# A change to a kernel

A Trainium2 kernel in Tile for eight cores. Each change is traced through the code before it is run; then its result is given, and at the end why.

## The inputs

From the reference program:

~~~python
kernel_name = 'mk_conv_preact_d2_conv_nchw128_449385'
~~~

The reference program's inputs, by name, type and shape, before any split over the cores:

~~~text
x: bfloat16 [4, 128, 64, 160]
L0_conv_w1: bfloat16 [128, 128]
L0_conv_b1: bfloat16 [128]
L0_conv_g1: bfloat16 [128]
L0_conv_be1: bfloat16 [128]
L0_conv_m1: bfloat16 [128]
L0_conv_v1: bfloat16 [128]
L0_conv_off_w: bfloat16 [27, 256, 3, 3]
L0_conv_off_b: bfloat16 [27]
L0_conv_dcn_w: bfloat16 [128, 128, 3, 3]
L0_conv_dcn_b: bfloat16 [128]
L0_conv_g2: bfloat16 [128]
L0_conv_be2: bfloat16 [128]
L0_conv_m2: bfloat16 [128]
L0_conv_v2: bfloat16 [128]
L1_conv_kernel_td: bfloat16 [128, 1, 9, 128]
L1_conv_kernel_dt: bfloat16 [128, 1, 9, 128]
L1_conv_kernel_lr: bfloat16 [128, 1, 9, 128]
L1_conv_kernel_rl: bfloat16 [128, 1, 9, 128]
~~~

## The kernel

This version passes the check below.

~~~python
from contextlib import ExitStack
import numpy as np
import ml_dtypes
from concourse import bass, mybir
from concourse.libnrt import (
    TRN2_NUM_CORES_PER_NODE,
    PhysicalAddress,
    get_dma_mask_from_physical,
    logical_to_physical_core_id,
)
from concourse.masks import make_identity
C, H, W = 128, 64, 160
HH = 32
BF = mybir.dt.bfloat16
F32 = mybir.dt.float32
ALU = mybir.AluOpType
ACTF = mybir.ActivationFunctionType
POOL = mybir.EngineType.Pool
ENGS = {mybir.EngineType.PE, mybir.EngineType.DVE, mybir.EngineType.Activation, POOL, mybir.EngineType.SP}
WY, WX = 4, 6
SY, SX = 10, 12
NWR, NWC = 9, 27
CHUNKS = ((88, 160), (32, 88), (0, 32))
GROUPS = ((0, 2), (2, 5), (5, 9))
HP, WP = 38, 164
F = 36 * WP
def input_shard_spec():
    return {"x": (("core_a", "core_b"), None, None, None)}
def slot_x(t):
    return 12 * t
def slot_y(t):
    return 10 * t
def tables():
    ex = np.zeros((128, 128), np.float32)
    ey = np.zeros((128, 128), np.float32)
    em = np.zeros((128, 128), np.float32)
    cst = np.zeros((128, 3), np.float32)
    for t in range(9):
        ky, kx = t // 3 - 1, t % 3 - 1
        for s in range(SX):
            p = slot_x(t) + s
            for j in range(4):
                ex[32 * j + 2 * t + 1, p] = 1
            ex[27 + kx + 1, p] = 1
            cst[p, 0] = 3 - s
        for s in range(SY):
            p = slot_y(t) + s
            for j in range(4):
                ey[32 * j + 2 * t, p] = 1
                em[32 * j + 18 + t, p] = 1
            ey[32 + 27 + ky + 1, p] = 1
            cst[p, 1] = 3 - s
    for c in range(18):
        for j in range(4):
            ex[32 * j + c, 108 + c] = 1
        cst[108 + c, 2] = 1
    pat = np.zeros((128, 2, 2, W), np.float32)
    for d in range(3):
        for par in range(2):
            for r in range(2):
                pat[27 + d, par, r] = (np.arange(W) + d) % 6
                pat[32 + 27 + d, par, r] = (2 * par + r + d) % 4
    grp = np.zeros((128, 128), np.float32)
    for g in range(32):
        grp[4 * g:4 * g + 4, 4 * g:4 * g + 4] = 0.25
    msk = np.zeros((256, 2), np.float32)
    msk[:128, 1] = 1
    msk[128:, 0] = 1
    tb = np.concatenate([ex, ey, em, pat.reshape(128, -1)], 1).astype(ml_dtypes.bfloat16)
    return tb, np.concatenate([grp, cst], 1), msk
def arms(tc):
    for arm in tc.SwitchCoreId([POOL], n=4 * TRN2_NUM_CORES_PER_NODE):
        lg = arm.logical
        base = lg - lg % 8
        phys = [logical_to_physical_core_id(base + r, arm.node_id_4 & 1, trn_type="TRN2") for r in range(8)]
        yield lg % 8, arm.pa.phys, phys
def transfer(ps, pd, taken, n, src, dst, sem):
    free = get_dma_mask_from_physical(ps, pd) & ~taken
    mine = [e for e in range(16) if free >> e & 1][:n]
    assert len(mine) == n
    mask = sum(1 << e for e in mine)
    pa = PhysicalAddress.from_phys(pd)
    return mask, bass.RemoteDMATransfer(
        dma_engine_mask=mask, srcs=[src],
        dsts=[bass.Dst(dst, rid=pa.rid, pnc=pa.pnc, write_sem=sem)], alu_op=bass.HOSTGEN_ALU_COPY)
def gn_scale(nc, pool, psp, ab, grp, mhalf, eps, tag):
    ps = psp.tile([128, 2], F32, name="gnps" + tag)
    nc.tensor.matmul(ps[:], grp, ab[:], start=True, stop=True)
    m = pool.tile([128, 2], F32, name="gnm" + tag)
    nc.vector.tensor_scalar(m[:], ps[:], 1.0, None, ALU.mult)
    v = pool.tile([128, 1], F32, name="gnv" + tag)
    nc.vector.scalar_tensor_tensor(out=v[:], in0=m[:, 0:1], scalar=m[:, 0:1], in1=m[:, 1:2], op0=ALU.mult, op1=ALU.subtract)
    e = pool.tile([128, 1], F32, name="gne" + tag)
    nc.vector.tensor_scalar(e[:], v[:], -1.0, eps, ALU.mult, ALU.add)
    r = pool.tile([128, 1], F32, name="gnr" + tag)
    nc.gpsimd.tensor_tensor(r[:], e[:], mhalf[:], ALU.pow)
    nb = pool.tile([128, 1], F32, name="gnb" + tag)
    nc.vector.scalar_tensor_tensor(out=nb[:], in0=m[:, 0:1], scalar=-1.0, in1=r[:], op0=ALU.mult, op1=ALU.mult)
    return r, nb
def bn_fold(nc, pool, raw, tag, mhalf):
    e = pool.tile([128, 1], F32, name="bne" + tag)
    nc.vector.tensor_scalar(e[:], raw[:, 3:4], 1.0, 1e-5, ALU.mult, ALU.add)
    r = pool.tile([128, 1], F32, name="bnr" + tag)
    nc.gpsimd.tensor_tensor(r[:], e[:], mhalf[:], ALU.pow)
    d = pool.tile([128, 1], F32, name="bnd" + tag)
    nc.vector.tensor_tensor(d[:], raw[:, 4:5], raw[:, 2:3], ALU.subtract)
    yield
    inv = pool.tile([128, 1], F32, name="bni" + tag)
    nc.vector.tensor_tensor(inv[:], r[:], raw[:, 0:1], ALU.mult)
    bias = pool.tile([128, 1], F32, name="bnb" + tag)
    nc.vector.scalar_tensor_tensor(out=bias[:], in0=d[:], scalar=inv[:], in1=raw[:, 1:2], op0=ALU.mult, op1=ALU.add)
    yield inv, bias
def kernel(tc, ins, outs):
    nc = tc.nc
    x, out = ins["x"], outs[0]
    with ExitStack() as whole:
        keep = whole.enter_context(tc.sbuf_pool(name="keep", bufs=1))
        xr = keep.tile([128, H + 10, W], BF, name="xr")
        for a, b in ((0, 8), (8, 16), (16, 32), (32, 48), (48, 64)):
            nc.sync.dma_start(out=xr[:, 4 + a:4 + b, :], in_=x[0, :, a:b, :])
        grp = keep.tile([128, 131], F32, name="grp")
        ident = keep.tile([128, 128], BF, name="ident")
        mhalf = keep.tile([128, 1], F32, name="mhalf")
        st2 = keep.tile([128, 16, 6], F32, name="st2")
        warm = keep.tile([128, 1], F32, name="warm")
        mvs = keep.tile([128, 2], F32, name="mvs")
        mvo = keep.tile([128, 2], F32, name="mvo")
        dummy = keep.tile([128, 1], BF, name="dummy")
        nc.vector.memset(warm[:], 0.0)
        nc.scalar.activation(warm[:], warm[:], ACTF.Sigmoid)
        nc.gpsimd.memset(mhalf[:], -0.5)
        make_identity(nc, ident[:])
        l1 = ExitStack()
        with tc.sbuf_pool(name="l0", bufs=1) as pool, tc.tile_pool(name="hatd", bufs=1, space=bass.MemoryType.DRAM) as dram:
            K = conv_state(tc, ins, pool, dram, xr, st2, grp, ident, mhalf)
            with tc.sbuf_pool(name="smp", bufs=2) as sp:
                smp = Sampler(nc, sp, K, K["xf"])
                prepare(tc, ins, K, smp.sbt[0])
                tcc = whole.enter_context(ExitStack())
                cc = tcc.enter_context(tc.collective(replica_groups=[list(range(8))], shared_outs=[xr[:], mvs[:], dummy[:]], sems=2))
                passed = cc.remote_sem_update_broadcast(cc.sems[1]).ins
                offsets(tc, K, smp)
                conv_out(tc, ins, K, smp)
            far_offsets(tc, K)
            nc.vector.bn_aggr(out=mvo[:], in_=st2[:].rearrange("p a b -> p (a b)"))
            nc.vector.scalar_tensor_tensor(out=mvo[:, 1:2], in0=mvo[:, 0:1], scalar=mvo[:, 0:1], in1=mvo[:, 1:2], op0=ALU.mult, op1=ALU.add)
            for rank, ps, phys in arms(tc):
                h = rank % 2
                half = xr[:, 4 + 32 * h:36 + 32 * h, :]
                m1, t1 = transfer(ps, phys[rank ^ 1], 0, 1, mvo[:], mvs[:], cc.sems[0].sem)
                m2, t2 = transfer(ps, phys[rank ^ 1], m1, 15, half, half, cc.sems[0].sem)
                cc.remote_dma_fused([t2, t1])
            cell = l1.enter_context(tc.sbuf_pool(name="l1", bufs=1, side="right"))
            z = cell.tile([128, W, H + 8], BF, name="z")
            wk = {n: cell.tile([128, 9, 128], BF, name="wk" + n) for n in ("td", "dt", "lr", "rl")}
            with tc.sbuf_pool(name="yp", bufs=1) as yp:
                y = yp.tile([128, H, W + 8], BF, name="y")
                with tc.psum_pool(name="l1g", bufs=2) as pg:
                    for i, n in enumerate(wk):
                        raw = K["xn"][:].rearrange("p a b -> p (a b)")[:, 1152 * i:1152 * i + 1152].rearrange("p (k c) -> p k c", k=9)
                        for a in (0, 5):
                            b = min(9, a + 5)
                            p = pg.tile([128, 5, 128], BF, name="ptk")
                            for k in range(a, b):
                                nc.tensor.transpose(p[:, k - a, :], raw[:, k, :], ident[:])
                            nc.scalar.copy(wk[n][:, a:b, :], p[:, 0:b - a, :])
                    nc.gpsimd.memset(y[:, :, 0:4], 0.0)
                    nc.gpsimd.memset(y[:, :, 164:168], 0.0)
                    nc.gpsimd.memset(z[:, :, 0:4], 0.0)
                    nc.gpsimd.memset(z[:, :, 68:72], 0.0)
                    cc.wait_inc(cc.sems[0], 16, acquire=[xr[:], mvs[:]])
                    cc.wait_inc(cc.sems[1], passed.remote_sem_inc(), acquire=[dummy[:]])
                    tcc.close()
                    ab = cell.tile([128, 2], F32, name="ab2")
                    nc.vector.tensor_scalar(ab[:], mvs[:], 0.5, None, ALU.mult)
                    nc.vector.scalar_tensor_tensor(out=ab[:], in0=mvo[:], scalar=0.5, in1=ab[:], op0=ALU.mult, op1=ALU.add)
                    rs, nb = gn_scale(nc, cell, pg, ab, grp[:, 0:128], mhalf, 1e-5, "2")
                sweep_rows(tc, xr[:, 4:68, :], y, z, wk, rs, nb)
        sweep_columns(tc, out, xr[:, 4:68, :], z, wk, ident)
        l1.close()
def conv_state(tc, ins, pool, dram, xr, st2, grp, ident, mhalf):
    nc = tc.nc
    K = dict(x=ins["x"], half=nc.partition_id() % 2, pool=pool, xr=xr, st2=st2, grp=grp, ident=ident, mhalf=mhalf)
    K["hxd"] = [dram.tile([SX, b - a, 9, 4 * WP], BF, name=f"hxd{j}") for j, (a, b) in enumerate(GROUPS)]
    K["hyd"] = [dram.tile([SY, b - a, 9, 4 * WP], BF, name=f"hyd{j}") for j, (a, b) in enumerate(GROUPS)]
    K["woff"] = pool.tile([128, 18, 32], BF, name="woff")
    K["wd"] = pool.tile([128, 9, 128], BF, name="wd")
    K["w1"] = pool.tile([128, 128], BF, name="w1")
    K["xf"] = pool.tile([128, 42, 168], BF, name="xf")
    K["xn"] = pool.tile([128, 34, W], BF, name="xn")
    K["ff"] = pool.tile([128, 34, 162], BF, name="ff")
    K["bias"] = {n: pool.tile([128, 1], F32, name="bias" + n) for n in ("ex", "ey", "em")}
    K["bt"] = pool.tile([128, 1], F32, name="bt")
    K["b1"] = pool.tile([128, 1], F32, name="b1")
    K["tbt"] = pool.tile([128, 1024], BF, name="tbt")
    K["tb"] = {n: K["tbt"][:, 128 * i:128 * i + 128] for i, n in enumerate(("ex", "ey", "em"))}
    K["mk"] = pool.tile([128, 2], F32, name="mk")
    K["nvi"] = pool.tile([1, 2], mybir.dt.int32, name="nvi")
    K["nvf"] = pool.tile([1, 2], F32, name="nvf")
    K["mx"] = pool.tile([128, 2 * W], BF, name="mx")
    return K
def prepare(tc, ins, K, dwt):
    nc = tc.nc
    x, xr, grp, ident, mhalf, half = (K[n] for n in ("x", "xr", "grp", "ident", "mhalf", "half"))
    xf, xn, ff, mk, tbt, tb, bias, pool = (K[n] for n in ("xf", "xn", "ff", "mk", "tbt", "tb", "bias", "pool"))
    tbh, fth, msk = tables()
    cst = grp[:, 128:131]
    dw = K["dw"] = dwt[:].rearrange("p a b -> p (a b)")[:, 0:1152].rearrange("p (c k) -> p c k", k=9)
    def slabs(i):
        a, b = ((0, 8), (8, 16), (16, 29), (29, 42))[i]
        rs, nb = K["rs"], K["nb"]
        a2, b2 = max(0, a - 4), min(34, b - 4)
        nc.scalar.activation(xn[:, a2:b2, :], xr[:, bass.ds(half * 32 + 3 + a2, b2 - a2), :], ACTF.Identity, bias=nb[:], scale=rs[:])
        nc.vector.tensor_scalar(xf[:, a:b, 4:164], xr[:, bass.ds(half * 32 + a, b - a), ::-1], rs[:], nb[:], ALU.mult, ALU.add)
        if i == 0:
            nc.vector.tensor_scalar(xf[:, 0:4, 4:164], xf[:, 0:4, 4:164], mk[:, 0:1], None, ALU.mult)
    with (
        tc.sbuf_pool(name="prep", bufs=1) as prep,
        tc.psum_pool(name="preps", bufs=1) as pps,
        tc.manual_schedule(engines=ENGS),
    ):
        ow = prep.tile([32, 256, 9], BF, name="ow")
        w1r = prep.tile([128, 128], BF, name="w1r")
        ob = prep.tile([27, 1], BF, name="ob")
        raw = prep.tile([128, 10], BF, name="bnraw")
        names = ("g1", "be1", "m1", "v1", "b1", "g2", "be2", "m2", "v2", "dcn_b")
        for i in range(5):
            nc.gpsimd.dma_start(out=raw[:, i:i + 1], in_=ins["L0_conv_" + names[i]][:].unsqueeze(1))
        nc.gpsimd.memset(ow[:], 0.0)
        nc.gpsimd.dma_start(out=ob[:], in_=ins["L0_conv_off_b"][:].unsqueeze(1))
        nc.gpsimd.dma_start(out=mk[:], in_=nc.inline_tensor(msk, name="t_msk")[bass.ds(half * 128, 128), :])
        nc.gpsimd.memset(xr[:, 0:4, :], 0.0)
        nc.gpsimd.memset(xr[:, 68:74, :], 0.0)
        nc.gpsimd.memset(xf[:, :, 0:4], 0.0)
        nc.gpsimd.memset(xf[:, :, 164:168], 0.0)
        nc.gpsimd.memset(K["mx"][96:128, :], 0.0)
        nc.sync.dma_start(out=ow[0:27], in_=ins["L0_conv_off_w"].rearrange("o c a b -> o c (a b)"))
        nc.sync.dma_start(out=w1r[:], in_=ins["L0_conv_w1"][:, :])
        nc.sync.dma_start(out=grp[:], in_=nc.inline_tensor(fth, name="t_grp")[:, :])
        nc.sync.dma_start(out=tbt[:], in_=nc.inline_tensor(tbh, name="t_tb")[:, :])
        nc.sync.dma_start(out=dw, in_=ins["L0_conv_dcn_w"].rearrange("o c a b -> o c (a b)"))
        for i in range(5, 10):
            nc.sync.dma_start(out=raw[:, i:i + 1], in_=ins["L0_conv_" + names[i]][:].unsqueeze(1))
        xv = xr[:, 4:68, :].rearrange("p h w -> p (h w)")
        st = prep.tile([128, 13, 6], F32, name="st")
        acc = prep.tile([128, 2, 2], F32, name="acc")
        junk = ff[:].rearrange("p a b -> p (a b)")
        for n, i in enumerate([0, 1, 2, 3, 4, 10, 11, 12, 13, 14, 15, 16, 17]):
            nc.vector.bn_stats(out=st[:, n, :], in_=xv[:, 512 * i:512 * i + 512])
            if n == 8:
                fold1 = bn_fold(nc, pool, raw[:, 0:5], "1", mhalf)
                next(fold1)
            if n == 11:
                inv1, c1 = next(fold1)
                nc.vector.tensor_copy(K["b1"][:], c1[:])
        for k, (a, b) in enumerate(((5, 10), (18, 20))):
            nc.scalar.activation(junk[:, 0:512 * (b - a)], xv[:, 512 * a:512 * b], ACTF.Identity, accum_out=acc[:, k, 0:1])
            nc.scalar.activation(junk[:, 0:512 * (b - a)], xv[:, 512 * a:512 * b], ACTF.Square, accum_out=acc[:, k, 1:2])
        mv = prep.tile([128, 2], F32, name="mv")
        nc.vector.bn_aggr(out=mv[:], in_=st[:].rearrange("p a b -> p (a b)"))
        ab = prep.tile([128, 2], F32, name="ab")
        nc.vector.scalar_tensor_tensor(out=mv[:, 1:2], in0=mv[:, 0:1], scalar=mv[:, 0:1], in1=mv[:, 1:2], op0=ALU.mult, op1=ALU.add)
        nc.vector.tensor_tensor(acc[:, 0, :], acc[:, 0, :], acc[:, 1, :], ALU.add)
        nc.vector.tensor_scalar(acc[:, 0, :], acc[:, 0, :], 1.0 / 10240, None, ALU.mult)
        nc.vector.scalar_tensor_tensor(out=ab[:], in0=mv[:], scalar=0.65, in1=acc[:, 0, :], op0=ALU.mult, op1=ALU.add)
        pt = pps.tile([128, 18, 32], BF, name="pt")
        for hf in range(2):
            for k in range(9):
                nc.tensor.transpose(pt[:, hf * 9 + k, :], ow[:, 128 * hf:128 * hf + 128, k], ident[0:32, 0:32])
        rs, nb = gn_scale(nc, pool, pps, ab, grp[:, 0:128], mhalf, 1e-5, "1")
        K.update(rs=rs, nb=nb)
        nc.gpsimd.memset(ff[:, :, 0:1], 0.0)
        nc.gpsimd.memset(ff[:, :, 161:162], 0.0)
        nc.scalar.activation(w1r[:], w1r[:], ACTF.Identity, scale=inv1[:])
        p2 = pps.tile([128, 128], BF, name="ptv")
        nc.tensor.transpose(p2[:], w1r[:], ident[:])
        nc.scalar.copy(K["w1"][:], p2[:])
        nc.scalar.copy(K["woff"][:], pt[:])
        slabs(0)
        pb = pps.tile([128, 3], F32, name="pb")
        for i, n in enumerate(("ex", "ey", "em")):
            nc.tensor.matmul(pb[:, i:i + 1], tb[n][0:27, :], ob[:], start=True, stop=True, skip_group_check=True)
        nc.vector.tensor_tensor(bias["ex"][:], pb[:, 0:1], cst[:, 0:1], ALU.add)
        nc.vector.tensor_tensor(bias["ey"][:], pb[:, 1:2], cst[:, 1:2], ALU.add)
        nc.vector.tensor_copy(bias["em"][:], pb[:, 2:3])
        fold2 = bn_fold(nc, pool, raw[:, 5:10], "2", mhalf)
        next(fold2)
        slabs(1)
        slabs(2)
        slabs(3)
        inv2, c2 = next(fold2)
        nc.vector.tensor_copy(K["bt"][:], c2[:])
        nc.vector.tensor_scalar(dw, dw, inv2[:], None, ALU.mult)
        nc.vector.tensor_scalar(xf[:, 36:42, 4:164], xf[:, 36:42, 4:164], mk[:, 1:2], None, ALU.mult)
def offset_conv(nc, K, po, g):
    m = 0
    for hf in range(2):
        for k in range(9):
            ky, kx = k // 3 - 1, k % 3 - 1
            j = m % 4
            if hf == 0:
                rhs = K["xf"][:, 2 * g + 4 + ky:2 * g + 6 + ky, 4 + kx:164 + kx]
            else:
                rhs = K["ff"][:, 2 * g + 1 + ky:2 * g + 3 + ky, 1 + kx:161 + kx]
            nc.tensor.matmul(po[32 * j:32 * j + 32], K["woff"][:, hf * 9 + k, :], rhs, start=m < 4, stop=m >= 14, skip_group_check=True)
            m += 1
def pattern(K, g):
    return K["tbt"][:, 384 + (g % 2) * 2 * W:384 + (g % 2 + 1) * 2 * W].rearrange("p (r w) -> p r w", r=2)
def offsets(tc, K, smp):
    nc = tc.nc
    xn, ff, mk, b1, w1, mx, bias = (K[n] for n in ("xn", "ff", "mk", "b1", "w1", "mx", "bias"))
    with (
        tc.sbuf_pool(name="hat", bufs=1) as hp,
        tc.sbuf_pool(name="offp", bufs=3) as op,
        tc.psum_pool(name="offps", bufs=2) as ops,
    ):
        hx, hy = hat_planes(nc, hp)
        off = {}
        def feat(g):
            p = ops.tile([128, 2, W], F32, name="pm")
            nc.tensor.matmul(p[:], w1[:], xn[:, 2 * g:2 * g + 2, :], start=True, stop=True)
            if g % 2:
                nc.scalar.activation(ff[:, 2 * g:2 * g + 2, 1:161], p[:], ACTF.Identity, bias=b1[:])
            else:
                nc.vector.tensor_scalar(ff[:, 2 * g:2 * g + 2, 1:161], p[:], b1[:], None, ALU.add)
            if g == 0:
                nc.vector.tensor_scalar(ff[:, 0:1, 1:161], ff[:, 0:1, 1:161], mk[:, 0:1], None, ALU.mult)
            if g == 16:
                nc.vector.tensor_scalar(ff[:, 33:34, 1:161], ff[:, 33:34, 1:161], mk[:, 1:2], None, ALU.mult)
        def conv(g):
            po = ops.tile([128, 2, W], F32, name="po")
            offset_conv(nc, K, po, g)
            off[g] = op.tile([128, 2, W], BF, name="o27", bufs=4)
            nc.vector.tensor_tensor(off[g][:], po[:], pattern(K, g), ALU.add)
        with tc.manual_schedule(engines=ENGS):
            for g in range(3):
                feat(g)
            for i in range(9):
                if i < 8:
                    conv(2 * i)
                    conv(2 * i + 1)
                    for g in (2 * i + 3, 2 * i + 4):
                        if g < 17:
                            feat(g)
                if i == 4:
                    for a, b in ((0, 8), (8, 9)):
                        p = ops.tile([128, b - a, 128], BF, name="po")
                        for k in range(a, b):
                            nc.tensor.transpose(p[:, k - a, :], K["dw"][:, :, k], K["ident"][:])
                        nc.scalar.copy(K["wd"][:, a:b, :], p[:])
                if i == 8:
                    smp.product(0, 0)
                    smp.product(0, 1)
                if i:
                    for g in (2 * i - 2, 2 * i - 1):
                        ax = hats(nc, op, ops, K, [off[g]], g, bias["ex"], bias["ey"], hx, hy)
                        nc.vector.tensor_tensor(mx[96:128, :], mx[96:128, :], ax[96:128].rearrange("p a b -> p (a b)"), ALU.max)
                if i == 8:
                    smp.spread(2)
                if i in (2, 5, 8):
                    store_hats(nc, K, hx, hy, i // 3)
                if i == 2:
                    smp.spread(0)
                    smp.spread(1)
                    smp.window_copy(0)
            smp.product(0, 2)
            for _ in smp.transposes(0, ops, "po", nc.scalar.copy):
                pass
def conv_out(tc, ins, K, smp):
    nc = tc.nc
    xr, st2, ff, bt, ident, half = (K[n] for n in ("xr", "st2", "ff", "bt", "ident", "half"))
    with (
        tc.sbuf_pool(name="smp2", bufs=3) as sp2,
        tc.psum_pool(name="psx", bufs=2) as psx,
        tc.psum_pool(name="pss", bufs=4) as pss,
        tc.psum_pool(name="psw", bufs=2) as psw,
    ):
        def finish(g, p):
            nc.tensor.matmul(p[:], ident[:], ff[:, 2 * g + 1:2 * g + 3, 1:161], start=False, stop=True, skip_group_check=True)
            o = sp2.tile([128, 2, W], BF, name="orl")
            nc.scalar.activation(o[:], p[:], ACTF.Relu, bias=bt[:])
            rows = xr[:, bass.ds(half * 32 + 4 + 2 * g, 2), :]
            nc.gpsimd.tensor_tensor(rows, o[:], rows, ALU.add)
            return lambda: nc.vector.bn_stats(out=st2[:, g, :], in_=rows.rearrange("p a b -> p (a b)"))
        def rings():
            m1 = sp2.tile([128, 1], F32, name="m1")
            nc.vector.tensor_reduce(m1[96:128], K["mx"][96:128, :], mybir.AxisListType.X, ALU.max)
            m2 = sp2.tile([128, 1], BF, name="m2")
            nc.vector.tensor_tensor(m2[96:128], m1[96:128], K["grp"][96:128, 130:131], ALU.mult)
            pq = psw.tile([128, 2, W], F32, name="pw")
            pf = pq[0:1, 0, 0:32]
            nc.tensor.matmul(pf, m2[96:128, :], ident[96:128, 96:128], start=True, stop=True)
            m3 = sp2.tile([1, 2], F32, name="m3")
            nc.vector.tensor_reduce(m3[:, 0:1], pf, mybir.AxisListType.X, ALU.max)
            nc.vector.tensor_scalar(m3[:, 1:2], m3[:, 0:1], 0.1, 1.2, ALU.mult, ALU.add)
            nc.vector.tensor_scalar(m3[:, 1:2], m3[:, 1:2], 14.0, None, ALU.min)
            nc.vector.scalar_tensor_tensor(out=m3[:, 1:2], in0=m3[:, 0:1], scalar=3.0, in1=m3[:, 1:2], op0=ALU.is_ge, op1=ALU.mult)
            nc.vector.tensor_copy(K["nvi"][:, 0:1], m3[:, 1:2])
            nc.vector.tensor_scalar(m3[:, 0:1], m3[:, 1:2], 7.0, None, ALU.min)
            nc.vector.tensor_copy(K["nvi"][:, 1:2], m3[:, 0:1])
            nc.vector.tensor_copy(K["nvf"][:], K["nvi"][:])
        def weights():
            raw = K["xn"][:].rearrange("p a b -> p (a b)")
            for i, n in enumerate(("td", "dt", "lr", "rl")):
                nc.sync.dma_start(out=raw[:, 1152 * i:1152 * i + 1152].rearrange("p (k c) -> p k c", k=9), in_=ins["L1_conv_kernel_" + n][:, 0, :, :])
        with tc.manual_schedule(engines=ENGS):
            smp.run({1: rings, 7: weights}, sp2, psx, pss, psw, finish)
def far_offsets(tc, K):
    nc = tc.nc
    x, half, xr, st2, nvi = K["x"], K["half"], K["xr"], K["st2"], K["nvi"]
    n = nc.values_load(nvi[0:1, 0:1], min_val=0, max_val=14)
    ny = nc.values_load(nvi[0:1, 1:2], min_val=0, max_val=7)
    PR, PC = 216, 504
    with tc.If(n > 0):
        with tc.tile_pool(name="fbd", bufs=1, space=bass.MemoryType.DRAM) as dp, tc.sbuf_pool(name="fb", bufs=1) as fb:
            xpad = dp.tile([128, PR, PC], BF, name="xpad")
            acc = fb.tile([128, HH, W], F32, name="acc")
            xs = fb.tile([128, 42, 168], BF, name="xs")
            zero = fb.tile([128, 2, W], BF, name="zero")
            one = fb.tile([1, 128], F32, name="one")
            vb = fb.tile([128, 2], F32, name="vb")
            fx0 = fb.tile([128, 1], F32, name="fx0")
            fx = fb.tile([128, 1], F32, name="fx")
            fy = fb.tile([128, 1], F32, name="fy")
            nc.vector.memset(acc[:], 0.0)
            nc.vector.memset(zero[:], 0.0)
            nc.vector.memset(one[:], 1.0)
            with tc.sbuf_pool(name="fbz", bufs=1) as zp, tc.psum_pool(name="fbp", bufs=1) as pp:
                zt = zp.tile([128, 8, PC], BF, name="zt")
                nc.vector.memset(zt[:], 0.0)
                for r in range(0, PR, 8):
                    nc.sync.dma_start(out=xpad[:, r:r + 8, :], in_=zt[:])
                xa = zp.tile([128, H, W], BF, name="xa")
                xq = zp.tile([128, H, W], BF, name="xq")
                nc.sync.dma_start(out=xa[:], in_=x[0])
                nc.vector.tensor_scalar(xq[:], xa[:, :, ::-1], K["rs"][:], K["nb"][:], ALU.mult, ALU.add)
                nc.sync.dma_start(out=xpad[:, 74:74 + H, 172:172 + W], in_=xq[:])
                p = pp.tile([128, 2], F32, name="vbp")
                nc.tensor.matmul(p[:], one[:], K["nvf"][:], start=True, stop=True)
                nc.vector.tensor_copy(vb[:], p[:])
            nc.vector.scalar_tensor_tensor(out=fx0[:], in0=vb[:, 0:1], scalar=12.0, in1=K["bias"]["ex"][:], op0=ALU.mult, op1=ALU.add)
            nc.vector.scalar_tensor_tensor(out=fy[:], in0=vb[:, 1:2], scalar=10.0, in1=K["bias"]["ey"][:], op0=ALU.mult, op1=ALU.add)
            with tc.For_i(0, 2 * ny + 1, 1) as ia:
                nc.vector.tensor_copy(fx[:], fx0[:])
                with tc.For_i(0, 2 * n + 1, 1) as ib:
                    r0 = nc.s_assert_within(half * 32 + 70 + ia * 10 - ny * 10, 0, PR - 42)
                    c0 = nc.s_assert_within(168 + ib * 12 - n * 12, 0, PC - 168)
                    nc.sync.dma_start(out=xs[:], in_=xpad[:, bass.ds(r0, 42), bass.ds(c0, 168)])
                    with (
                        tc.sbuf_pool(name="fbh", bufs=1) as hp,
                        tc.sbuf_pool(name="fbo", bufs=2) as op,
                        tc.psum_pool(name="fbops", bufs=2) as ops,
                    ):
                        hx, hy = hat_planes(nc, hp)
                        for g in range(16):
                            po = ops.tile([128, 2, W], F32, name="po")
                            offset_conv(nc, K, po, g)
                            of = op.tile([128, 2, W], F32, name="of")
                            nc.vector.tensor_tensor(of[:], po[:], pattern(K, g), ALU.add)
                            hi = op.tile([128, 2, W], BF, name="hi")
                            nc.vector.tensor_copy(hi[:], of[:])
                            lo = op.tile([128, 2, W], BF, name="lo")
                            nc.vector.tensor_tensor(lo[:], of[:], hi[:], ALU.subtract)
                            hats(nc, op, ops, K, [hi, lo], g, fx, fy, hx, hy)
                        for j in range(len(GROUPS)):
                            store_hats(nc, K, hx, hy, j)
                    with (
                        tc.sbuf_pool(name="fbs", bufs=1) as sp,
                        tc.sbuf_pool(name="fbs2", bufs=1) as sp2,
                        tc.psum_pool(name="fbx", bufs=2) as psx,
                        tc.psum_pool(name="fbss", bufs=4) as pss,
                        tc.psum_pool(name="fbw", bufs=2) as psw,
                    ):
                        def finish(g, p):
                            nc.tensor.matmul(p[:], K["ident"][:], zero[:], start=False, stop=True, skip_group_check=True)
                            nc.vector.tensor_tensor(acc[:, 2 * g:2 * g + 2, :], acc[:, 2 * g:2 * g + 2, :], p[:], ALU.add)
                            return lambda: None
                        smp = Sampler(nc, sp, K, xs, lean=True)
                        smp.window_copy(0)
                        for _ in smp.transposes(0, psx):
                            pass
                        smp.spread(0)
                        smp.product(0)
                        smp.run({}, sp2, psx, pss, psw, finish)
                    nc.vector.tensor_scalar(fx[:], fx[:], -12.0, None, ALU.add)
                nc.vector.tensor_scalar(fy[:], fy[:], -10.0, None, ALU.add)
            own = xr[:, bass.ds(half * 32 + 4, 32), :]
            nc.sync.dma_start(out=own, in_=x[0, :, bass.ds(half * 32, 32), :])
            nc.vector.tensor_tensor(acc[:], acc[:], K["ff"][:, 1:33, 1:161], ALU.add)
            nc.scalar.activation(acc[:], acc[:], ACTF.Relu, bias=K["bt"][:])
            nc.vector.tensor_tensor(own, own, acc[:], ALU.add)
            for g in range(16):
                rows = xr[:, bass.ds(half * 32 + 4 + 2 * g, 2), :]
                nc.vector.bn_stats(out=st2[:, g, :], in_=rows.rearrange("p a b -> p (a b)"))
def hat_planes(nc, hp):
    hx = hp.tile([128, HP * WP + 8], BF, name="hx")
    hy = hp.tile([128, HP * WP + 8], BF, name="hy")
    for h in (hx, hy):
        v = h[:, 2 * WP:34 * WP].rearrange("p (r c) -> p r c", c=WP)
        nc.gpsimd.memset(h[:, 0:2 * WP], 0.0)
        nc.gpsimd.memset(h[:, 34 * WP:HP * WP + 8], 0.0)
        nc.gpsimd.memset(v[:, :, 0:2], 0.0)
        nc.gpsimd.memset(v[:, :, 162:164], 0.0)
    return hx, hy
def hats(nc, op, ops, K, o27, g, bx, by, hx, hy):
    def expand(p, n):
        for i, o in enumerate(o27):
            nc.tensor.matmul(p[:], K["tb"][n], o[:], start=i == 0, stop=i + 1 == len(o27))
    hv = [h[:, (2 * g + 2) * WP:(2 * g + 4) * WP].rearrange("p (r c) -> p r c", c=WP)[:, :, 2:162] for h in (hx, hy)]
    px = ops.tile([128, 2, W], F32, name="px")
    expand(px, "ex")
    ax = op.tile([128, 2, W], BF, name="ax")
    nc.scalar.activation(ax[:], px[:], ACTF.Abs, bias=bx[:])
    py = ops.tile([128, 2, W], F32, name="py")
    expand(py, "ey")
    ay = op.tile([128, 2, W], BF, name="ay")
    nc.scalar.activation(ay[:], py[:], ACTF.Abs, bias=by[:])
    pm = ops.tile([128, 2, W], F32, name="pm")
    expand(pm, "em")
    am = op.tile([128, 2, W], BF, name="am")
    nc.scalar.activation(am[:], pm[:], ACTF.Sigmoid, bias=K["bias"]["em"][:])
    nc.vector.tensor_scalar(hv[0], ax[:], 1.0, -1.0, ALU.min, ALU.add)
    nc.vector.tensor_scalar(ay[:], ay[:], 1.0, -1.0, ALU.min, ALU.add)
    nc.vector.tensor_tensor(hv[1], ay[:], am[:], ALU.mult)
    return ax
def store_hats(nc, K, hx, hy, j):
    r0, r1 = GROUPS[j]
    n = (r1 - r0) * 4 * WP
    for t in range(9):
        ky, kx = t // 3 - 1, t % 3 - 1
        o = (4 * r0 + 1 - ky) * WP + 1 - kx
        for eng, h, d, p, m in ((nc.sync, hx, K["hxd"], slot_x(t), SX), (nc.gpsimd, hy, K["hyd"], slot_y(t), SY)):
            eng.dma_start(out=d[j][:, :, t, :], in_=h[p:p + m, o:o + n].rearrange("p (k f) -> p k f", k=r1 - r0))
class Sampler:
    def __init__(self, nc, sp, K, xf, lean=False):
        self.nc, self.sp, self.K, self.xf = nc, sp, K, xf
        self.SB, self.S = {}, {}
        self.lean = lean
        self.sbt = [sp.tile([128, 36, 162], BF, name="SB0", bufs=1)]
    def spread(self, wr):
        nc, K = self.nc, self.K
        j = next(k for k, (a, b) in enumerate(GROUPS) if a <= wr < b)
        S = self.sp.tile([128, F], BF, name="S", bufs=2 if self.lean else 3)
        hyb = self.sp.tile([128, F], BF, name="hyb", bufs=1 if self.lean else 2)
        sx = K["hxd"][j][:, wr - GROUPS[j][0]].rearrange("s t f -> s (t f)")
        sy = K["hyd"][j][:, wr - GROUPS[j][0]].rearrange("s t f -> s (t f)")
        f = F // 3
        for t in range(3):
            nc.sync.dma_start(out=S[0:120, f * t:f * t + f], in_=sx[:, f * t:f * t + f].unsqueeze(0).broadcast_to([SY, SX, f]))
            nc.sync.dma_start(out=hyb[0:120, f * t:f * t + f], in_=sy[:, f * t:f * t + f].unsqueeze(1).broadcast_to([SY, SX, f]))
        self.S[wr] = S, hyb
    def product(self, wr, part=None):
        S, hyb = self.S[wr]
        f = F // 3
        for t in range(3) if part is None else (part,):
            self.nc.vector.tensor_tensor(S[0:120, f * t:f * t + f], S[0:120, f * t:f * t + f], hyb[0:120, f * t:f * t + f], ALU.mult)
    def window_copy(self, wr, copy=None):
        self.xw = self.sp.tile([128, NWC, SY, SX], BF, name="xw", bufs=1)
        for e in range(2):
            v = self.xf[:, 4 * wr:4 * wr + SY, 6 * e:6 * e + 162].rearrange("p a (w s) -> p a w s", s=6)
            (copy or self.nc.gpsimd.tensor_copy)(self.xw[:, :, :, 6 * e:6 * e + 6].rearrange("p w a s -> p a w s"), v)
    def transposes(self, wr, pool=None, name="pxt", copy=None):
        nc, xw = self.nc, self.xw
        xT = self.xT = self.sp.tile([128, NWC, 128], BF, name="xT")
        for a in range(0, NWC, 8):
            n = min(8, NWC - a)
            p = (pool or self.psx).tile([128, 8, 128], BF, name=name)
            for i in range(n):
                nc.tensor.transpose(p[0:120, i, :], xw[:, a + i, :, :].rearrange("p a b -> p (a b)"), self.K["ident"][:])
                if i + 1 < n:
                    yield
            (copy or nc.vector.tensor_copy)(xT[0:120, a:a + n, :], p[0:120, 0:n, :])
            yield
        if wr + 1 < NWR:
            self.window_copy(wr + 1, copy)
    def project(self, g):
        nc = self.nc
        p = self.psw.tile([128, 2, W], F32, name="pw")
        for t in range(9):
            ky, kx = t // 3 - 1, t % 3 - 1
            q0 = 2 * g + 1 + ky
            parts = [(0, 2)] if q0 // 4 == (q0 + 1) // 4 else [(0, 1), (1, 2)]
            for a, b in parts:
                q = q0 + a
                src = self.SB[q // 4][:, 4 * t + q % 4:4 * t + q % 4 + b - a, 1 + kx:161 + kx]
                nc.tensor.matmul(p[:, a:b, :], self.K["wd"][:, t, :], src, start=t == 0, stop=False, skip_group_check=True)
            yield
        self.late.append(self.finish(g, p))
    def sample(self, wr, xT, steps):
        nc = self.nc
        sb = self.SB[wr] = self.sbt[wr % 3]
        nr = 4 if wr + 1 < NWR else 2
        S = self.S[wr][0][:].rearrange("p (k c) -> p k c", c=WP)
        for wa in range(0, NWC, 2):
            n = min(2, NWC - wa)
            p = self.pss.tile([128, 9, 4, 12], F32, name="psm")
            for i in range(n):
                wc = wa + i
                if nr == 4:
                    rhs = S[0:120, :, 6 * wc:6 * wc + 6]
                    o = p[:].rearrange("p t r c -> p (t r) c")[:, :, 6 * i:6 * i + 6]
                else:
                    rhs = S[0:120].rearrange("p (t r) c -> p t r c", t=9)[:, :, 0:nr, 6 * wc:6 * wc + 6]
                    o = p[:, :, 0:nr, 6 * i:6 * i + 6]
                nc.tensor.matmul(o, xT[0:120, wc, :], rhs, start=True, stop=True, skip_group_check=True)
            dst = sb[:].rearrange("p (t r) c -> p t r c", t=9)[:, :, 0:nr, 6 * wa:6 * wa + 6 * n]
            nc.scalar.copy(dst, p[:, :, 0:nr, 0:6 * n])
            left = 14 - wa // 2 - 1
            for _ in range(-(-len(steps) // max(left, 1)) if left else len(steps)):
                if steps:
                    steps.pop(0)()
    def run(self, extra, sp2, psx, pss, psw, finish):
        self.sp2, self.psx, self.pss, self.psw, self.finish = sp2, psx, pss, psw, finish
        def one(g):
            return lambda: next(g, None)
        def many(g, n):
            return [one(g) for _ in range(n)]
        self.late = []
        self.sbt += [sp2.tile([128, 36, 162], BF, name=f"SB{i}", bufs=1) for i in (1, 2)]
        for wr in range(NWR):
            cur = self.xT
            late, self.late = self.late, []
            rest = late + ([extra[wr]] if wr in extra else [])
            ahead = wr + 1 if self.lean else wr + 2
            if ahead < NWR and ahead not in self.S:
                self.spread(ahead)
            turn, prod, proj = [], [], []
            if wr + 1 < NWR:
                turn = many(self.transposes(wr + 1), NWC + 1)
                prod = [(lambda t: lambda: self.product(wr + 1, t))(t) for t in range(3)]
            for g in (2 * wr - 3, 2 * wr - 2):
                if g >= 0:
                    proj += many(self.project(g), 10)
            work = proj[0:8] + rest[0:1] + turn[0:8] + prod[0:1] + turn[8:16] + proj[8:13] + prod[1:2] + turn[16:24] + rest[1:] + turn[24:] + prod[2:] + proj[13:]
            self.sample(wr, cur, work)
        late, self.late = self.late, []
        for f in late:
            f()
        for _ in self.project(15):
            pass
        for f in self.late:
            f()
PED = {mybir.EngineType.PE, mybir.EngineType.DVE}
def sweep_rows(tc, x1v, y, z, wk, rs, nb):
    nc = tc.nc
    nc.vector.tensor_scalar(y[:, 0:2, 4:164], x1v[:, 0:2, :], rs[:], nb[:], ALU.mult, ALU.add)
    for a, b in ((2, 4), (4, 8), (8, 16), (16, 32), (32, 48), (48, 64)):
        nc.scalar.activation(y[:, a:b, 4:164], x1v[:, a:b, :], ACTF.Identity, bias=nb[:], scale=rs[:])
    with tc.psum_pool(name="ps1", bufs=8) as psp, tc.manual_schedule(engines=PED):
        def tail(i, h):
            nc.gpsimd.tensor_copy(z[:, :, 4 + h], y[:, h, 4:164])
        sweep(nc, psp, y, W, wk["td"], list(range(H)), (52, 28, 28), None)
        sweep(nc, psp, y, W, wk["dt"], list(range(H - 1, -1, -1)), (52, 28, 28), tail)
def sweep_columns(tc, out, x1v, z, wk, ident):
    nc = tc.nc
    with tc.sbuf_pool(name="fin", bufs=1) as fin:
        fc = [fin.tile([128, H, b - a], BF, name=f"fc{i}") for i, (a, b) in enumerate(CHUNKS)]
        G = [fin.tile([128, 4, H, b - a], BF, name=f"G{i}") for i, (a, b) in enumerate(CHUNKS)]
        for g in G:
            nc.gpsimd.memset(g[:], 0.0)
        with tc.psum_pool(name="ps2", bufs=7) as psp, tc.psum_pool(name="ps2w", bufs=1) as psw, tc.manual_schedule(engines=PED):
            sweep(nc, psp, z, H, wk["lr"], list(range(W)), (36, 16, 12), None, (psw.tile([128, 96], F32, name="idle"), ident[:]))
        with (
            tc.psum_pool(name="ps3", bufs=7) as psp,
            tc.psum_pool(name="ps3w", bufs=1) as psw,
            tc.collective(replica_groups=[list(range(8))], shared_outs=[g[:] for g in G], sems=len(CHUNKS)) as tcc,
            tc.manual_schedule(engines=PED),
        ):
            def arrive(c):
                a, b = CHUNKS[c]
                for i in range(4):
                    (nc.sync, nc.scalar)[i % 2].dma_start(out=out[i][:, :, a:b], in_=G[c][:, i])
            def last(i, w):
                c = next(k for k, (a, b) in enumerate(CHUNKS) if a <= w < b)
                a, b = CHUNKS[c]
                nc.gpsimd.tensor_tensor(fc[c][:, :, w - a], x1v[:, :, w], z[:, w, 4:68], ALU.add)
                if c and w == b - 8:
                    for rank, ps, phys in arms(tc):
                        if rank == 0:
                            tcc.wait_inc(tcc.sems[c - 1], 96, acquire=[G[c - 1][:]])
                    arrive(c - 1)
                if w > a:
                    return
                for rank, ps, phys in arms(tc):
                    h = rank % 2
                    mask, t = transfer(ps, phys[0], 0, 16 if rank < 4 else 8, fc[c][:, 32 * h:32 * h + 32, :], G[c][:, rank // 2, 32 * h:32 * h + 32, :], tcc.sems[c].sem)
                    tcc.remote_dma_fused([t])
                    if rank == 0 and c == len(CHUNKS) - 1:
                        tcc.wait_inc(tcc.sems[c], 96, acquire=[G[c][:]])
            sweep(nc, psp, z, H, wk["rl"], list(range(W - 1, -1, -1)), (36, 16, 12), last, (psw.tile([128, 96], F32, name="idle"), ident[:]))
        arrive(len(CHUNKS) - 1)
def pieces(s, n, width, left, right):
    b = [b for b in range((-4 * s) % width, n, width) if left <= b <= n - right]
    return zip([0] + b, b + [n])
def sweep(nc, psp, buf, n, wk, lines, shape, after, warm=None):
    if after:
        after(0, lines[0])
    for s in range(1, len(lines)):
        cur, prev = lines[s], lines[s - 1]
        for lo, hi in pieces(s, n, *shape):
            p = psp.tile([128, 96], mybir.dt.float32, name="swp")
            for k in range(9):
                nc.tensor.matmul(p[:, 0:hi - lo], wk[:, k, :], buf[:, prev, lo + k:hi + k], start=k == 0, stop=k == 8)
            nc.vector.scalar_tensor_tensor(out=buf[:, cur, 4 + lo:4 + hi], in0=p[:, 0:hi - lo], scalar=0.0,
                                           in1=buf[:, cur, 4 + lo:4 + hi], op0=ALU.max, op1=ALU.add)
        if warm:
            nc.tensor.matmul(warm[0][:], warm[1], warm[1][:, 0:96], start=True, stop=True, skip_group_check=True)
        if after:
            after(s, cur)
~~~

## The check

Each version is built for the chip and then run in the instruction-level simulator with its race detector on. The run must end, and the outputs must be finite and agree with the reference within bounds. A version can fail by a data race, a semaphore race, a deadlock, NaN or inf, wrong values, a read of memory that it has not written, or a refusal by the build. The simulator fills memory that was never written with NaN and refuses most reads of bytes that still belong to an earlier tile. Tile gives a tile its slot at its first write; tiles of one tag take their slots in the order in which the code first writes them, while other ready work may be reordered; a deadlock over slots is found when the kernel is built.

## Change 1, to the kernel above

~~~diff
--- before.py
+++ after.py
@@ -20,7 +20,7 @@
 WY, WX = 4, 6
 SY, SX = 10, 12
 NWR, NWC = 9, 27
-CHUNKS = ((88, 160), (32, 88), (0, 32))
+CHUNKS = ((88, 160), (38, 88), (0, 38))
 GROUPS = ((0, 2), (2, 5), (5, 9))
 HP, WP = 38, 164
 F = 36 * WP
@@ -136,10 +136,10 @@
             with tc.sbuf_pool(name="smp", bufs=2) as sp:
                 smp = Sampler(nc, sp, K, K["xf"])
                 prepare(tc, ins, K, smp.sbt[0])
+                offsets(tc, K, smp)
                 tcc = whole.enter_context(ExitStack())
                 cc = tcc.enter_context(tc.collective(replica_groups=[list(range(8))], shared_outs=[xr[:], mvs[:], dummy[:]], sems=2))
                 passed = cc.remote_sem_update_broadcast(cc.sems[1]).ins
-                offsets(tc, K, smp)
                 conv_out(tc, ins, K, smp)
             far_offsets(tc, K)
             nc.vector.bn_aggr(out=mvo[:], in_=st2[:].rearrange("p a b -> p (a b)"))
@@ -207,13 +207,19 @@
     cst = grp[:, 128:131]
     dw = K["dw"] = dwt[:].rearrange("p a b -> p (a b)")[:, 0:1152].rearrange("p (c k) -> p c k", k=9)
     def slabs(i):
-        a, b = ((0, 8), (8, 16), (16, 29), (29, 42))[i]
+        a, b = ((0, 8), (8, 16), (16, 24), (24, 33), (33, 42))[i]
         rs, nb = K["rs"], K["nb"]
         a2, b2 = max(0, a - 4), min(34, b - 4)
         nc.scalar.activation(xn[:, a2:b2, :], xr[:, bass.ds(half * 32 + 3 + a2, b2 - a2), :], ACTF.Identity, bias=nb[:], scale=rs[:])
         nc.vector.tensor_scalar(xf[:, a:b, 4:164], xr[:, bass.ds(half * 32 + a, b - a), ::-1], rs[:], nb[:], ALU.mult, ALU.add)
         if i == 0:
             nc.vector.tensor_scalar(xf[:, 0:4, 4:164], xf[:, 0:4, 4:164], mk[:, 0:1], None, ALU.mult)
+        if i == 4:
+            nc.vector.tensor_scalar(xf[:, 36:42, 4:164], xf[:, 36:42, 4:164], mk[:, 1:2], None, ALU.mult)
+    def weights():
+        inv2, c2 = next(fold2)
+        nc.vector.tensor_copy(K["bt"][:], c2[:])
+        nc.vector.tensor_scalar(dw, dw, inv2[:], None, ALU.mult)
     with (
         tc.sbuf_pool(name="prep", bufs=1) as prep,
         tc.psum_pool(name="preps", bufs=1) as pps,
@@ -222,7 +228,7 @@
         ow = prep.tile([32, 256, 9], BF, name="ow")
         w1r = prep.tile([128, 128], BF, name="w1r")
         ob = prep.tile([27, 1], BF, name="ob")
-        raw = prep.tile([128, 10], BF, name="bnraw")
+        raw = K["raw"] = pool.tile([128, 10], BF, name="bnraw")
         names = ("g1", "be1", "m1", "v1", "b1", "g2", "be2", "m2", "v2", "dcn_b")
         for i in range(5):
             nc.gpsimd.dma_start(out=raw[:, i:i + 1], in_=ins["L0_conv_" + names[i]][:].unsqueeze(1))
@@ -283,15 +289,10 @@
         nc.vector.tensor_tensor(bias["ex"][:], pb[:, 0:1], cst[:, 0:1], ALU.add)
         nc.vector.tensor_tensor(bias["ey"][:], pb[:, 1:2], cst[:, 1:2], ALU.add)
         nc.vector.tensor_copy(bias["em"][:], pb[:, 2:3])
-        fold2 = bn_fold(nc, pool, raw[:, 5:10], "2", mhalf)
+        fold2 = bn_fold(nc, pool, K["raw"][:, 5:10], "2", mhalf)
         next(fold2)
         slabs(1)
-        slabs(2)
-        slabs(3)
-        inv2, c2 = next(fold2)
-        nc.vector.tensor_copy(K["bt"][:], c2[:])
-        nc.vector.tensor_scalar(dw, dw, inv2[:], None, ALU.mult)
-        nc.vector.tensor_scalar(xf[:, 36:42, 4:164], xf[:, 36:42, 4:164], mk[:, 1:2], None, ALU.mult)
+    K.update(rest=[lambda: slabs(2), lambda: slabs(3), lambda: slabs(4), weights])
 def offset_conv(nc, K, po, g):
     m = 0
     for hf in range(2):
@@ -342,6 +343,8 @@
                     for g in (2 * i + 3, 2 * i + 4):
                         if g < 17:
                             feat(g)
+                if i < 4:
+                    K["rest"][i]()
                 if i == 4:
                     for a, b in ((0, 8), (8, 9)):
                         p = ops.tile([128, b - a, 128], BF, name="po")
@@ -674,19 +677,16 @@
                 c = next(k for k, (a, b) in enumerate(CHUNKS) if a <= w < b)
                 a, b = CHUNKS[c]
                 nc.gpsimd.tensor_tensor(fc[c][:, :, w - a], x1v[:, :, w], z[:, w, 4:68], ALU.add)
-                if c and w == b - 8:
-                    for rank, ps, phys in arms(tc):
-                        if rank == 0:
-                            tcc.wait_inc(tcc.sems[c - 1], 96, acquire=[G[c - 1][:]])
-                    arrive(c - 1)
                 if w > a:
                     return
                 for rank, ps, phys in arms(tc):
                     h = rank % 2
                     mask, t = transfer(ps, phys[0], 0, 16 if rank < 4 else 8, fc[c][:, 32 * h:32 * h + 32, :], G[c][:, rank // 2, 32 * h:32 * h + 32, :], tcc.sems[c].sem)
                     tcc.remote_dma_fused([t])
-                    if rank == 0 and c == len(CHUNKS) - 1:
+                    if rank == 0:
                         tcc.wait_inc(tcc.sems[c], 96, acquire=[G[c][:]])
+                if c < len(CHUNKS) - 1:
+                    arrive(c)
             sweep(nc, psp, z, H, wk["rl"], list(range(W - 1, -1, -1)), (36, 16, 12), last, (psw.tile([128, 96], F32, name="idle"), ident[:]))
         arrive(len(CHUNKS) - 1)
 def pieces(s, n, width, left, right):
~~~

### Trace

1. The hunks in order.
 - `CHUNKS` becomes (88,160), (38,88), (0,38). This resizes `fc1`, `fc2`, `G1`, `G2`.
 - `offsets` moves ahead of `tc.collective(...)` and the `passed` broadcast.
 - `slabs` gets five row ranges. The `mk[:, 1:2]` mask moves into slab 4, and a `weights` closure is added.
 - `bnraw` moves from pool `prep` to `l0`.
 - The tail of `prepare` becomes `K["rest"]`.
 - `offsets` calls `K["rest"][i]()` for i in 0..3.
 - `last` waits for each chunk directly after sending it and stores all but the last chunk there.

2. Chunks. The widths are 72, 50 and 38, summing to 160, so the totals are unchanged. `G1` is 4·64·50·2 = 25600 bytes and `G2` is 19456; `fc1` is 6400 and `fc2` is 4864. The three ranges tile 0..159 without a gap, so `next(k ...)` always finds one: w = 88 gives c = 0, w = 87 and 38 give c = 1, w = 37 gives c = 2. Column index `w - a` tops out at 49 and 37, inside the tiles. Each send moves 32·72, 32·50 or 32·38 elements per partition, with equal source and destination shapes. `out[i][:, :, 38:88]` matches 50 columns of `G[1][:, i]`.

3. Does every `xn` and `xf` row get written exactly once? For `xf`: 0..8, 8..16, 16..24, 24..33, 33..42. For `xn`, with `max(0,a-4)` and `min(34,b-4)`: 0..4, 4..12, 12..20, 20..29, 29..34. All rows are covered. The highest `xr` row for half = 1 is 32+42 = 74, the tile's end, and its border rows are zeroed in `prepare`. The `xn` read starts at 35+29 = 64 and ends at 69.

4. Are the rows there when `offsets` reads them? Before the loop, slabs 0 and 1 give `xn` 0..12 and `xf` 0..16, and `feat(0..2)` reads `xn` 0..6.
 - i = 0: `conv(1)` reads `xf` rows 5..9 (end excluded) and `ff` rows 2..6. `feat(4)` reads `xn` 8..10. Then slab 2 runs.
 - i = 1: `feat(6)` reads `xn` 12..14, just written. `conv(3)` reads `xf` 9..13. Then slab 3 runs.
 - i = 2: `conv(5)` reads `xf` 13..17, and row 16 came from slab 2. `feat(8)` reads `xn` 16..18. Slab 4 follows, then `window_copy(0)` reads `xf` 0..10.
 - i = 3: `feat(10)` reads `xn` 20..22, from slab 3. `weights` follows.
 - i = 7: `conv(15)` reads `xf` 33..37, whose row 36 is masked by then; `ff` 30..34 comes from `feat(15)` and `feat(16)`.
 Each read follows its writer in code, and Tile adds the waits between ACT, DVE and PE.

5. The mask. `mk[:, 1:2]` multiplies rows 36:42 after slab 4 writes 33..42, in code order on DVE, once. The first reader of row 36 is `conv(15)` at i = 7. This gives the same values as before.

6. Who holds the data that `weights` reads after `prep` has closed? `r` and `d` of `fold2` come from `pool`, which is `l0`. `raw[:, 0:1]` and `raw[:, 1:2]` of its slice are now in `l0` through `K["raw"] = pool.tile(...)`. `rs` and `nb` come from `gn_scale(nc, pool, ...)`, also `l0`, and `mk` and `xf` are `l0` too. None of the deferred closures touches `ow`, `w1r`, `ob`, `st` or `acc`. The name `fold2` is bound in `prepare` before the closure runs, and `next(fold2)` at i = 3 is the generator's second step.

7. New first writes of `bni2` and `bnb2` occur while `hat` and `offp` are open above `l0`. Is a slot available? `wd`, another `l0` tile, already takes its first write in the same scope at i == 4, through `nc.scalar.copy(K["wd"][:, a:b, :], p[:])`. These tiles are 4 bytes wide, and `bnraw`, 20 bytes padded to 32, adds 32 bytes to `l0`. The growth is negligible.

8. `dw` lives in `smp.sbt[0]`. `weights` scales it at i = 3, and the transposes read `K["dw"]` at i = 4. `SB0` gets its samples only in `run`, inside `conv_out`. `K["bt"]` is first read in `finish`, also in `conv_out`. Order holds.

9. Could a peer overwrite `xr` while slabs 2 to 4 still read the halo rows of the other half? The slabs run inside `offsets`, which now precedes the collective that shares `xr[:]`, so those reads come before the region is offered. The peer sends only after its own `far_offsets`. `conv_out` still touches only own rows, `half * 32 + 4 + 2 * g`. The `sems[0]` wait stays at 16 = 1 + 15 engines, and `passed` is still waited on through `remote_sem_inc()`. The later broadcast is issued by every core without a wait on a partner's `xr` data, so no cycle arises.

10. `last`. The removed block waited 96 on `sems[c-1]` at `w == b - 8`; the replacement waits 96 on `sems[c]` in the sending arm. Ranks 0..3 send with 16 engines and ranks 4..7 with 8: 64 + 32 = 96, on one semaphore per chunk. Rank 0's own send precedes its wait in the arm. Then `arrive(c)` reads `G[c]` after `acquire=[G[c][:]]`. For c = 2, the final `arrive` stands after the context, as before, so each chunk is stored once.

11. Can rank 0's Pool stall close a cycle? While it waits at w = 88, PE and DVE continue: `z` columns below 88 are written by DVE from PSUM, and neither waits for Pool's `fc` add, since those adds only read `z` columns already final. Other ranks send chunk 0 at w = 88 of their own sweep, and of rank 0 they need only its collective readiness, given at entry. No other rank waits on rank 0's later chunks. The stall costs time only. Non-zero ranks store zeroed `G`, since their `G` memset precedes the collective.

12. Operands: the slab activation and `tensor_scalar` keep the same engines and SBUF operands; neither gains a PSUM operand. ACT and DVE queues in `manual_schedule` follow code order, and each inserted instruction depends only on earlier code, so the order is acyclic.

13. Weighing: the riskiest new access is the slab read of `xr` halo rows during `offsets`, closed by the collective's move below `offsets`. Next is `raw` outliving `prep`, closed by its move to `l0`. No fault was met; the forecast is a pass.

Verdict before the run: it passes the check (chance of passing: 85 in 100).

### Result

The version passed the check.

## Why change 1 passed

A near version failed with a data race:

~~~text
concourse.bass_interp.WorkerRaceCondition: Worker process crashed during simulation: 1 (exit code 1), 3 (exit code 1), 7 (exit code 1)
Worker 1 raised bass_rust.RaceCondition: Multi-core race on xr_97: prior op issued by core 0, current op issued by core 1 (detected on core 0)
WRITE(xr_97) without proper synchronization with prior op READ(xr_97) which is core 0 Activation instruction #23, but this WRITE is only synchronized with core 0 Activation instructions through #10.
[cut]
~~~

From that version to this one:

~~~diff
--- before.py
+++ after.py
@@ -21,5 +21,5 @@
 SY, SX = 10, 12
 NWR, NWC = 9, 27
-CHUNKS = ((88, 160), (32, 88), (0, 32))
+CHUNKS = ((88, 160), (38, 88), (0, 38))
 GROUPS = ((0, 2), (2, 5), (5, 9))
 HP, WP = 38, 164
@@ -137,8 +137,8 @@
                 smp = Sampler(nc, sp, K, K["xf"])
                 prepare(tc, ins, K, smp.sbt[0])
+                offsets(tc, K, smp)
                 tcc = whole.enter_context(ExitStack())
                 cc = tcc.enter_context(tc.collective(replica_groups=[list(range(8))], shared_outs=[xr[:], mvs[:], dummy[:]], sems=2))
                 passed = cc.remote_sem_update_broadcast(cc.sems[1]).ins
-                offsets(tc, K, smp)
                 conv_out(tc, ins, K, smp)
             far_offsets(tc, K)
@@ -678,9 +678,4 @@
                 a, b = CHUNKS[c]
                 nc.gpsimd.tensor_tensor(fc[c][:, :, w - a], x1v[:, :, w], z[:, w, 4:68], ALU.add)
-                if c and w == b - 8:
-                    for rank, ps, phys in arms(tc):
-                        if rank == 0:
-                            tcc.wait_inc(tcc.sems[c - 1], 96, acquire=[G[c - 1][:]])
-                    arrive(c - 1)
                 if w > a:
                     return
@@ -689,6 +684,8 @@
                     mask, t = transfer(ps, phys[0], 0, 16 if rank < 4 else 8, fc[c][:, 32 * h:32 * h + 32, :], G[c][:, rank // 2, 32 * h:32 * h + 32, :], tcc.sems[c].sem)
                     tcc.remote_dma_fused([t])
-                    if rank == 0 and c == len(CHUNKS) - 1:
+                    if rank == 0:
                         tcc.wait_inc(tcc.sems[c], 96, acquire=[G[c][:]])
+                if c < len(CHUNKS) - 1:
+                    arrive(c)
             sweep(nc, psp, z, H, wk["rl"], list(range(W - 1, -1, -1)), (36, 16, 12), last, (psw.tile([128, 96], F32, name="idle"), ident[:]))
         arrive(len(CHUNKS) - 1)
~~~

The change defers `slabs(2)`, `slabs(3)` and `slabs(4)` into `offsets`, and each reads `xr` in place, for instance `nc.scalar.activation(xn[:, a2:b2, :], xr[:, bass.ds(half * 32 + 3 + a2, b2 - a2), :], ...)`. On an even core (`half` 0) the ranges of `slabs(4)` include rows of the other core's half (`xr` row 36 for `xn`, rows 36 to 41 for `xf`), which the partner later overwrites with `transfer(..., half, half, ...)`. What keeps the partner's write behind these reads is the position of `tc.collective(... shared_outs=[xr[:], mvs[:], dummy[:]] ...)`: `offsets(tc, K, smp)` now stands above it, so the deferred reads precede the point where `xr` is shared.

The near version kept `offsets` below the collective and the `passed` broadcast. Its message reports a WRITE of `xr_97` issued by core 1, against core 0's READ in Activation instruction #23, with ordering only through Activation #10. Counted in code order, the tenth ScalarE instruction is the `xn` activation of `slabs(1)`, the last one before the collective, and the 23rd is that of `slabs(4)`; the only transfer that writes a peer's `xr` is the half-transfer. The other hunks change only `CHUNKS` and `last`, which write no `xr`.

In the kernel before the change all slabs ran in `prepare`, above the collective, so `offsets` could stay below it. The deciding rule comes from the message together with the code: a peer's write is ordered only after local reads that precede the sharing, unless a later signal or send that the peer waits for follows those reads.

On a chip. No chip run of this version is shown, and a pass in the simulator leaves that open.

The trace in hindsight. The forecast was right; step 9 decided it, naming the halo reads and the collective's new place.

Step 10 errs with "waited 96 on `sems[c-1]` at `w == b - 8`; the replacement waits 96": `wait_inc` only declares the count and executes nothing; `arrive(c)`, which reads `G[c]`, is what waits. The sum 4·16 + 4·8 = 96 is right.

Step 11 errs for the same reason with "rank 0's Pool stall" and "The stall costs time only": the declaration does not hold Pool. Its conclusion, no cycle, stands.

Step 9's "`sems[0]` wait stays at 16 = 1 + 15 engines" recounts correctly. The pass settles, for the simulator, the slab order of step 4 and the `bnraw` lifetime of step 6.

To carry over. When reads of bytes that a peer will overwrite, in a buffer listed in `shared_outs`, are moved later in the code, check that they still precede the collective that shares it, or a later signal or send that the peer waits for, since a peer's write is ordered only after the reads before such a point.
